# A change to a kernel

A Trainium2 kernel in raw Bass. Each change is traced through the code before it is run; then its result is given, and at the end why.

## The inputs

From the reference program:

~~~python
kernel_name = 'mk_adj_resnorm_d1_adj_r2_044b35'
_drawn_inputs = setup_inputs
def setup_inputs(seed: int=0):
    np.random.seed(seed)
    _w = jnp.asarray
    def _rec_inputs():
        import jax
        import jax.numpy as jnp
        _gk = jax.random.key(seed)
        x = -0.0005207 + 1.001 * jax.random.normal(jax.random.fold_in(_gk, 1), (4096, 128), jnp.float32)
        _a = jax.random.bernoulli(jax.random.fold_in(_gk, 2), 0.00390625, (4096, 4096))
        adj = _a.astype(jnp.int32)
        return (x, adj)
    x, adj = _rec_inputs()
    def _L0_gnn_setup():
        import jax, jax.numpy as jnp
        import numpy as np
        N = 4096
        IN_F = 128
        OUT_F = 128
        ALPHA = 0.2
        NEG_INF = -1000000000000.0
        def _xavier(key, shape, gain=1.414):
            fan_in, fan_out = (shape[0], shape[1])
            bound = gain * np.sqrt(6.0 / (fan_in + fan_out))
            return jax.random.uniform(key, shape, jnp.float32, -bound, bound)
        key = jax.random.key(seed)
        k1, k2, k3, k4 = jax.random.split(key, 4)
        inp = jax.random.normal(k1, (N, IN_F), jnp.float32)
        adj = jax.random.randint(k2, (N, N), 0, 2, jnp.int32)
        W = _xavier(k3, (IN_F, OUT_F))
        a = _xavier(k4, (2 * OUT_F, 1))
        return {'inp': inp, 'adj': adj, 'W': W, 'a': a}
    _L0_gnn_all = _L0_gnn_setup()
    _L0_gnn_in = {k: v for k, v in _L0_gnn_all.items() if k in ('W', 'a')}
    del _L0_gnn_all
    return {'x': x, 'adj': adj, 'L0_gnn_W': _L0_gnn_in['W'], 'L0_gnn_a': _L0_gnn_in['a']}
def setup_inputs(seed=0):
    import zlib
    import numpy as np
    out = dict(_drawn_inputs(seed))
    spreads = {}
    factors = {}
    for name, (base, spread) in spreads.items():
        noise = np.random.default_rng([zlib.crc32(name.encode()), seed]).standard_normal(out[name].shape)
        drawn = base * np.exp(spread * noise) if base else spread * noise
        out[name] = jnp.asarray(drawn.astype(out[name].dtype))
    for name, factor in factors.items():
        out[name] = (out[name] * factor).astype(out[name].dtype)
    return out
~~~

## The kernel

This version passes the check below.

~~~python
from contextlib import ExitStack
import numpy as np
import concourse.bass as bass
from concourse import mybir
F32 = mybir.dt.float32
BF16 = mybir.dt.bfloat16
I32 = mybir.dt.int32
ALU = mybir.AluOpType
ACT = mybir.ActivationFunctionType
AX = mybir.AxisListType
P = 128
N = 4096
TILES = 8
ROWS = TILES * P
CHUNKS = N // ROWS
STEPS = N // P
PAIR = 2
UNITS = STEPS // PAIR
ADJ_RING = 4
BODY = ADJ_RING
TURNS = UNITS // BODY
MASK_RING = BODY
P_RING = PAIR * BODY
GROUP = 2
GROUPS = TILES // GROUP
GROUPED = 8
WARMING = 9
HSUM_AT = 5
TOTALS_AT = 7
EXP_AT = 1
RESIDUAL_AT, MOMENTS_AT, RESULT_AT = 3, 4, 6
YW = P + 1
HW = P + 2
YS = 132
BANK = 512
SLOT = 256
ALPHA = 0.2
LIFT = 60.0
CUT = float(np.exp(np.float64(LIFT + 1.0)))
STEEP = 1.0e6
EPS = 1e-5
def gat_layer(nc, x_rows, x_cols, packed, adj, out, r_dram):
    with ExitStack() as ctx:
        def sb(name, shape, dt=F32):
            return ctx.enter_context(nc.sbuf_tensor(name, shape, dt))
        def sem(name):
            return ctx.enter_context(nc.semaphore(name))
        xT = sb("xT", [P, N])
        weights = sb("weights", [P, 3 * P + 4])
        wT, a_sb = weights[:, 0:P], weights[:, P:P + 2]
        w_ext, ident = weights[:, P + 2:2 * P + 4], weights[:, 2 * P + 4:3 * P + 4]
        ones_row = sb("ones_row", [1, P])
        ones_sq = sb("ones_sq", [P, P])
        wa = sb("wa", [P, 2])
        wa1_wide = sb("wa1_wide", [P, P])
        halves = sb("halves", [P, N // 2])
        warm = sb("warm", [P, BANK], BF16)
        table_junk = sb("table_junk", [P, 1])
        x_sum_wide = sb("x_sum_wide", [P, P])
        s2 = sb("s2", [P, STEPS])
        s1 = sb("s1", [P, STEPS])
        r_cols = sb("r_cols", [P, STEPS])
        r_turned_sb = sb("r_turned_sb", [STEPS, P])
        part_max = sb("part_max", [P, 1])
        top_one = sb("top_one", [1, 1])
        q_bias = sb("q_bias", [P, 1])
        f_bias = sb("f_bias", [P, 1])
        q = sb("q", [P, STEPS])
        f = sb("f", [P, STEPS])
        r = sb("r", [P, N])
        h_sum = sb("h_sum", [P, P])
        y = sb("y", [P, STEPS * YS])
        adj_ring = sb("adj_ring", [P, ADJ_RING, PAIR, ROWS], I32)
        mask_ring = sb("mask_ring", [P, MASK_RING, PAIR, ROWS], BF16)
        p_ring = sb("p_ring", [P, P_RING, ROWS])
        x_sb = sb("x_sb", [P, 2, ROWS])
        empty = sb("empty", [P, TILES])
        total = sb("total", [P, TILES])
        scale = sb("scale", [P, TILES])
        num = sb("num", [P, ROWS])
        h_new = sb("h_new", [P, ROWS])
        exp_h = sb("exp_h", [P, ROWS])
        part_sum = sb("part_sum", [P, ROWS])
        resid = sb("resid", [P, ROWS])
        stats = sb("stats", [P, TILES, 6])
        moments = sb("moments", [P, TILES, 2])
        eps_col = sb("eps_col", [P, 1])
        sigm_bias = sb("sigm_bias", [P, 1])
        var_eps = sb("var_eps", [P, TILES])
        power = sb("power", [P, TILES])
        rstd = sb("rstd", [P, TILES])
        res = sb("res", [P, 2, ROWS])
        ps = ctx.enter_context(nc.psum_tensor("ps", [P, 8 * BANK], F32))
        def acc(chunk):
            half = (chunk % 2) * 4 * BANK
            return ps[:, half:half + 4 * BANK].rearrange("p (n c) -> p n c", c=SLOT)
        y3 = y[:, :].rearrange("p (t c) -> p t c", c=YS)
        small_bank = ps[:, 3 * BANK:4 * BANK]
        wa_ps = small_bank[:, 0:2]
        top_ps = small_bank[:, 2:3]
        max_ps = small_bank[0:1, P:2 * P]
        s1_ps = ps[:, 0:ROWS]
        r_turned_ps = ps[0:STEPS, 4 * BANK:4 * BANK + P]
        hsum_ps = ps[:, 5 * BANK:5 * BANK + P]
        warm_ps = ps[:, 0:BANK]
        w_landed = sem("w_landed")
        xT_landed = [sem(f"xT_landed{c}") for c in range(CHUNKS)]
        adj_landed = [sem(f"adj_landed{s}") for s in range(ADJ_RING)]
        x_landed = [sem("x_landed0"), sem("x_landed1")]
        stored = [sem("stored0"), sem("stored1")]
        last_stored = sem("last_stored")
        consts_set = sem("consts_set")
        wa_summed = sem("wa_summed")
        wa_copied = sem("wa_copied")
        wa1_spread = sem("wa1_spread")
        xsum_done = sem("xsum_done")
        xsum_spread = sem("xsum_spread")
        s2_copied = sem("s2_copied")
        part_max_done = sem("part_max_done")
        max_turned = sem("max_turned")
        top_found = sem("top_found")
        top_spread = sem("top_spread")
        bias_ready = sem("bias_ready")
        qf_ready = sem("qf_ready")
        s1_summed = sem("s1_summed")
        s1_copied = sem("s1_copied")
        r_cols_raw = sem("r_cols_raw")
        r_cols_cut = sem("r_cols_cut")
        r_turned = sem("r_turned")
        r_rows_ready = sem("r_rows_ready")
        r_stored = sem("r_stored")
        r_landed = sem("r_landed")
        r_raw = sem("r_raw")
        r_ready = sem("r_ready")
        hsum_summed = sem("hsum_summed")
        hsum_copied = sem("hsum_copied")
        h_summed = sem("h_summed")
        h_copied = [sem("h_copied_even"), sem("h_copied_odd")]
        y_first = sem("y_first")
        y_ready = sem("y_ready")
        warm_set = sem("warm_set")
        wa_set = sem("wa_set")
        first_mask = sem("first_mask")
        mask_ready = sem("mask_ready")
        p_ready = sem("p_ready")
        p_used = sem("p_used")
        last_sums = sem("last_sums")
        empty_found = sem("empty_found")
        total_done = sem("total_done")
        scale_ready = sem("scale_ready")
        num_ready = sem("num_ready")
        h_new_ready = sem("h_new_ready")
        exp_ready = sem("exp_ready")
        part_ready = sem("part_ready")
        resid_ready = sem("resid_ready")
        stats_ready = sem("stats_ready")
        moments_ready = sem("moments_ready")
        var_ready = sem("var_ready")
        rstd_ready = sem("rstd_ready")
        res_ready = sem("res_ready")
        last_res_ready = sem("last_res_ready")
        block = ctx.enter_context(nc.Block())
        @block.sync
        def _(sp):
            sp.dma_start(weights[:], packed).then_inc(w_landed, 16)
            for c in range(CHUNKS):
                sp.dma_start(xT[:, c * ROWS:(c + 1) * ROWS], x_cols[:, c * ROWS:(c + 1) * ROWS]).then_inc(xT_landed[c], 16)
            for s in range(ADJ_RING):
                sp.dma_start(adj_ring[:, s], adj[s]).then_inc(adj_landed[s], 16)
            with sp.Fori(1, CHUNKS * TURNS) as turn:
                for s in range(BODY):
                    sp.wait_ge(mask_ready, turn * BODY + (s - ADJ_RING + 1))
                    sp.dma_start(adj_ring[:, s], adj[bass.ds(turn * BODY + s, 1)].rearrange("u p k i -> p (u k) i")
                                 ).then_inc(adj_landed[s], 16)
            for g in range(GROUPS):
                cols = slice(g * GROUP * P, (g + 1) * GROUP * P)
                sp.wait_ge(last_res_ready, g + 1)
                sp.dma_start(out[CHUNKS - 1][:, cols], res[:, (CHUNKS - 1) % 2, cols]).then_inc(last_stored, 16)
            sp.wait_ge(last_stored, 16 * GROUPS)
        @block.gpsimd
        def _(pool):
            for c in range(CHUNKS):
                pool.wait_ge(xT_landed[c], 16)
            width = N // 2
            nc.gpsimd.tensor_tensor(halves[:, 0:width], xT[:, 0:width], xT[:, width:N], ALU.add).then_inc(xsum_done, 1)
            folds = 1
            while width > 1:
                width //= 2
                pool.wait_ge(xsum_done, folds)
                nc.gpsimd.tensor_tensor(halves[:, 0:width], halves[:, 0:width], halves[:, width:2 * width], ALU.add
                                        ).then_inc(xsum_done, 1)
                folds += 1
            pool.wait_ge(xsum_done, folds)
            pool.wait_ge(consts_set, 1)
            nc.gpsimd.tensor_scalar(x_sum_wide[:], ones_sq[:], halves[:, 0:1], None, ALU.mult).then_inc(xsum_spread, 1)
            for c in range(2):
                pool.dma_start(x_sb[:, c], x_rows[c]).then_inc(x_landed[c], 16)
            pool.wait_ge(r_rows_ready, 1)
            pool.dma_start(r_dram, r_turned_sb[:]).then_inc(r_stored, 16)
            pool.wait_ge(r_stored, 16)
            r_line = r_dram.rearrange("t p -> (t p)").unsqueeze(0)
            pool.dma_start(r[:, ROWS:N], r_line[:, ROWS:N].broadcast_to([P, N - ROWS])).then_inc(r_landed, 16)
            pool.wait_ge(qf_ready, 2)
            for c in range(1, CHUNKS):
                t = slice(c * TILES, (c + 1) * TILES)
                pool.wait_ge(h_copied[c % 2], c // 2 + 1)
                if c % 2 == 0:
                    pool.wait_ge(part_max_done, 1)
                nc.gpsimd.tensor_tensor(y3[:, t, 0:P], y3[:, t, 0:P],
                                        f[:, t].unsqueeze(2).broadcast_to([P, TILES, P]), ALU.mult).then_inc(y_ready, 1)
            def rows_of(tensor, tiles):
                return tensor[:, tiles[0] * P:(tiles[-1] + 1) * P]
            def new_h(g, before, tiles):
                t = slice(tiles[0], tiles[-1] + 1)
                pool.wait_ge(scale_ready, g + 1)
                pool.wait_ge(num_ready, g + 1)
                if before:
                    pool.wait_ge(resid_ready, before)
                nc.gpsimd.tensor_tensor(rows_of(h_new, tiles).rearrange("p (n c) -> p n c", c=P),
                                        rows_of(num, tiles).rearrange("p (n c) -> p n c", c=P),
                                        scale[:, t].unsqueeze(2).broadcast_to([P, len(tiles), P]), ALU.mult
                                        ).then_inc(h_new_ready, 1)
            def inverse_deviation(g, before, tiles):
                t = slice(tiles[0], tiles[-1] + 1)
                pool.wait_ge(moments_ready, g + 1)
                nc.gpsimd.tensor_scalar(var_eps[:, t], moments[:, t, 1], EPS, None, ALU.add).then_inc(var_ready, 1)
                pool.wait_ge(var_ready, g + 1)
                if before:
                    pool.wait_ge(res_ready, before)
                nc.gpsimd.tensor_tensor(rstd[:, t], var_eps[:, t], power[:, t], ALU.pow).then_inc(rstd_ready, 1)
            for c in range(CHUNKS - 1):
                new_h(c, c, range(TILES))
                pool.wait_ge(part_ready, c + 1)
                if c + 2 < CHUNKS:
                    pool.dma_start(x_sb[:, c % 2], x_rows[c + 2]).then_inc(x_landed[c % 2], 16)
                inverse_deviation(c, c, range(TILES))
                pool.wait_ge(res_ready, c + 1)
                pool.dma_start(out[c], res[:, c % 2]).then_inc(stored[c % 2], 16)
            groups = [range(g * GROUP, (g + 1) * GROUP) for g in range(GROUPS)]
            for g in range(GROUPS + 1):
                if g < GROUPS:
                    new_h(CHUNKS - 1 + g, CHUNKS - 1, groups[g])
                if g >= 1:
                    inverse_deviation(CHUNKS - 2 + g, CHUNKS - 1, groups[g - 1])
            pool.wait_ge(stored[0], 32)
            pool.wait_ge(stored[1], 16)
        @block.scalar
        def _(act):
            act.wait_ge(consts_set, 1)
            nc.scalar.activation(table_junk[:], eps_col[:], ACT.Exp)
            for c in (1, 3):
                act.wait_ge(h_summed, c + 1)
                nc.scalar.copy(y3[:, c * TILES:(c + 1) * TILES, 0:HW], acc(c)[:, :, 0:HW]).then_inc(h_copied[1], 1)
            act.wait_ge(s2_copied, 1)
            act.wait_ge(bias_ready, 2)
            nc.scalar.activation(f[:], s2[:], ACT.Exp, bias=f_bias[:], scale=ALPHA).then_inc(qf_ready, 1)
            act.wait_ge(s1_summed, 1)
            nc.scalar.activation(r[:, 0:ROWS], s1_ps, ACT.Exp, bias=q_bias[:], scale=-(1.0 - ALPHA)).then_inc(r_raw, 1)
            nc.scalar.activation(q[:], s2[:], ACT.Exp, bias=q_bias[:], scale=1.0 - ALPHA).then_inc(qf_ready, 1)
            act.wait_ge(s1_copied, 1)
            nc.scalar.activation(r_cols[:], s1[:], ACT.Exp, bias=q_bias[:], scale=-(1.0 - ALPHA)).then_inc(r_cols_raw, 1)
            def mask(s, landed, count=1):
                act.wait_ge(adj_landed[s], landed)
                nc.scalar.activation(mask_ring[:, s], adj_ring[:, s], ACT.Sigmoid,
                                     bias=sigm_bias[:], scale=STEEP).then_inc(mask_ready, count)
            def exp_of_h(g, before, tiles):
                cols = slice(tiles[0] * P, (tiles[-1] + 1) * P)
                act.wait_ge(h_new_ready, g + 1)
                if before:
                    act.wait_ge(part_ready, before)
                nc.scalar.activation(exp_h[:, cols], h_new[:, cols], ACT.Exp).then_inc(exp_ready, 1)
            for c in range(CHUNKS):
                for s in range(BODY):
                    unit = c * UNITS + s
                    if unit == 0:
                        act.wait_ge(first_mask, 1)
                        continue
                    if unit >= MASK_RING:
                        act.wait_ge(p_ready, PAIR * (unit - MASK_RING + 1))
                    mask(s, 16 * (c * TURNS + 1), 2 if unit == 1 else 1)
                def turn_of_masks(turn, exp_of=None):
                    for s in range(BODY):
                        act.wait_ge(p_ready, turn * (PAIR * BODY) + PAIR * (s - MASK_RING + 1))
                        mask(s, turn * 16 + 16)
                        if exp_of is not None and s == EXP_AT:
                            exp_of_h(exp_of, exp_of, range(TILES))
                if c >= 1:
                    turn_of_masks(c * TURNS + 1, c - 1)
                with act.Fori(c * TURNS + (2 if c >= 1 else 1), (c + 1) * TURNS) as turn:
                    turn_of_masks(turn)
            nc.scalar.activation(table_junk[:], eps_col[:], ACT.Exp)
            for g in range(GROUPS):
                exp_of_h(CHUNKS - 1 + g, CHUNKS - 1, range(g * GROUP, (g + 1) * GROUP))
        @block.vector
        def _(dve):
            nc.vector.memset(warm[:], 0.0).then_inc(warm_set, 1)
            nc.vector.memset(ones_row[:], 1.0)
            nc.vector.memset(power[:], -0.5)
            nc.vector.memset(ones_sq[:], 1.0)
            nc.vector.memset(sigm_bias[:], -0.5 * STEEP)
            nc.vector.memset(eps_col[:], EPS).then_inc(consts_set, 1)
            dve.wait_ge(wa_summed, 1)
            nc.vector.tensor_copy(wa[:], wa_ps).then_inc(wa_copied, 1)
            dve.wait_ge(wa_copied, 1)
            dve.wait_ge(consts_set, 1)
            nc.vector.tensor_copy(w_ext[:, P:HW], wa[:]).then_inc(wa_set, 1)
            nc.vector.tensor_scalar(wa1_wide[:], ones_sq[:], wa[:, 1:2], None, ALU.mult).then_inc(wa1_spread, 1)
            for c in (0, 2):
                dve.wait_ge(h_summed, c + 1)
                nc.vector.tensor_copy(y3[:, c * TILES:(c + 1) * TILES, 0:HW], acc(c)[:, :, 0:HW]).then_inc(h_copied[0], 1)
            dve.wait_ge(adj_landed[0], 16)
            nc.vector.tensor_scalar(mask_ring[:, 0], adj_ring[:, 0], 0.0, None, ALU.is_gt).then_inc(first_mask, 1)
            dve.wait_ge(h_copied[0], 2)
            dve.wait_ge(h_copied[1], 2)
            nc.vector.tensor_copy(s2[:], y3[:, :, P]).then_inc(s2_copied, 1)
            nc.vector.tensor_copy(s1[:], y3[:, :, YW]).then_inc(s1_copied, 1)
            dve.wait_ge(s2_copied, 1)
            nc.vector.reduce_max(part_max[:], s2[:], AX.X).then_inc(part_max_done, 1)
            dve.wait_ge(max_turned, 1)
            nc.vector.reduce_max(top_one[:], max_ps, AX.X).then_inc(top_found, 1)
            dve.wait_ge(top_spread, 1)
            nc.vector.tensor_scalar(q_bias[:], top_ps, -(1.0 - ALPHA), LIFT, ALU.mult, ALU.add).then_inc(bias_ready, 1)
            nc.vector.tensor_scalar(f_bias[:], top_ps, -ALPHA, None, ALU.mult).then_inc(bias_ready, 1)
            dve.wait_ge(qf_ready, 1)
            nc.vector.tensor_tensor(y3[:, 0:TILES, 0:P], y3[:, 0:TILES, 0:P],
                                    f[:, 0:TILES].unsqueeze(2).broadcast_to([P, TILES, P]), ALU.mult).then_inc(y_first, 1)
            nc.vector.tensor_copy(y3[:, :, P], f[:]).then_inc(y_first, 1)
            dve.wait_ge(r_raw, 1)
            nc.vector.tensor_scalar(r[:, 0:ROWS], r[:, 0:ROWS], CUT, None, ALU.min).then_inc(r_ready, 1)
            dve.wait_ge(r_cols_raw, 1)
            nc.vector.tensor_scalar(r_cols[:], r_cols[:], CUT, None, ALU.min).then_inc(r_cols_cut, 1)
            def weigh(rows, k, q_col):
                m = mask_ring[:, (k // PAIR) % MASK_RING, k % PAIR]
                nc.vector.scalar_tensor_tensor(p_ring[:, k % P_RING], rows, q_col, m, ALU.max, ALU.mult).then_inc(p_ready, 1)
            def totals(c, g, before, tiles):
                a = acc(c)
                t = slice(tiles[0], tiles[-1] + 1)
                nc.vector.tensor_scalar(empty[:, t], a[:, t, P], 0.0, None, ALU.is_equal).then_inc(empty_found, 1)
                dve.wait_ge(empty_found, g + 1)
                nc.vector.scalar_tensor_tensor(total[:, t], empty[:, t], float(N), a[:, t, P], ALU.mult, ALU.add
                                               ).then_inc(total_done, 1)
                dve.wait_ge(total_done, g + 1)
                nc.vector.reciprocal(scale[:, t], total[:, t]).then_inc(scale_ready, 1)
                dve.wait_ge(hsum_copied, 1)
                if before:
                    dve.wait_ge(h_new_ready, before)
                for n in tiles:
                    u = nc.vector.scalar_tensor_tensor(num[:, n * P:(n + 1) * P], h_sum[:], empty[:, n:n + 1], a[:, n, 0:P],
                                                       ALU.mult, ALU.add)
                u.then_inc(num_ready, 1)
            def residual(g, c, tiles):
                cols = slice(tiles[0] * P, (tiles[-1] + 1) * P)
                dve.wait_ge(exp_ready, g + 1)
                dve.wait_ge(x_landed[c % 2], 16 * (c // 2 + 1))
                nc.vector.scalar_tensor_tensor(part_sum[:, cols], exp_h[:, cols], 1.0, x_sb[:, c % 2, cols], ALU.min, ALU.add
                                               ).then_inc(part_ready, 1)
                dve.wait_ge(part_ready, g + 1)
                nc.vector.scalar_tensor_tensor(resid[:, cols], h_new[:, cols], 0.0, part_sum[:, cols], ALU.max, ALU.add
                                               ).then_inc(resid_ready, 1)
            def row_moments(g, tiles):
                dve.wait_ge(resid_ready, g + 1)
                for n in tiles:
                    u = nc.vector.bn_stats(stats[:, n], resid[:, n * P:(n + 1) * P])
                u.then_inc(stats_ready, 1)
                dve.wait_ge(stats_ready, g + 1)
                for n in tiles:
                    u = nc.vector.bn_aggr(moments[:, n], stats[:, n])
                u.then_inc(moments_ready, 1)
            def normalise(c, tiles):
                for n in tiles:
                    cols = slice(n * P, (n + 1) * P)
                    u = nc.vector.tensor_scalar(res[:, c % 2, cols], resid[:, cols], moments[:, n, 0:1], rstd[:, n:n + 1],
                                                ALU.subtract, ALU.mult)
                return u
            for c in range(CHUNKS):
                rows = r[:, c * ROWS:(c + 1) * ROWS]
                if c == 1:
                    dve.wait_ge(r_landed, 16)
                if c == 0:
                    dve.wait_ge(r_ready, 1)
                    dve.wait_ge(qf_ready, 2)
                for k in range(PAIR * BODY):
                    step = c * STEPS + k
                    if step == 0:
                        dve.wait_ge(first_mask, 1)
                    elif step % PAIR == 0:
                        dve.wait_ge(mask_ready, step // PAIR + 1)
                    if step >= P_RING:
                        dve.wait_ge(p_used, step - P_RING + 1)
                    weigh(rows, k, q[:, k:k + 1])
                    if step == 1:
                        dve.wait_ge(r_turned, 1)
                        nc.vector.tensor_copy(r_turned_sb[:], r_turned_ps).then_inc(r_rows_ready, 1)
                    if c == 0 and k == 7:
                        dve.wait_ge(hsum_summed, 1)
                        nc.vector.tensor_copy(h_sum[:], hsum_ps).then_inc(hsum_copied, 1)
                    if c >= 1 and k == TOTALS_AT:
                        dve.wait_ge(p_used, c * STEPS)
                        totals(c - 1, c - 1, c - 1, range(TILES))
                def turn_of_steps(turn, between):
                    for k in range(PAIR * BODY):
                        if k % PAIR == 0:
                            dve.wait_ge(mask_ready, turn * BODY + (c * UNITS + k // PAIR + 1))
                        dve.wait_ge(p_used, turn * (PAIR * BODY) + (c * STEPS + k - P_RING + 1))
                        weigh(rows, k, q[:, bass.ds(turn * (PAIR * BODY) + k, 1)])
                        if between:
                            between(k)
                def last_stages(k):
                    if k == RESIDUAL_AT:
                        residual(c - 1, c - 1, range(TILES))
                    if k == MOMENTS_AT:
                        row_moments(c - 1, range(TILES))
                    if k == RESULT_AT:
                        dve.wait_ge(rstd_ready, c)
                        if c - 1 >= 2:
                            dve.wait_ge(stored[(c - 1) % 2], 16 * ((c - 1) // 2))
                        normalise(c - 1, range(TILES)).then_inc(res_ready, 1)
                if c >= 1:
                    turn_of_steps(1, last_stages)
                with dve.Fori(2 if c >= 1 else 1, TURNS) as turn:
                    turn_of_steps(turn, None)
            c = CHUNKS - 1
            groups = [range(g * GROUP, (g + 1) * GROUP) for g in range(GROUPS)]
            for g in range(GROUPS + 2):
                if g < GROUPS:
                    dve.wait_ge(last_sums, g + 1)
                    totals(c, c + g, c, groups[g])
                if 1 <= g <= GROUPS:
                    residual(c + g - 1, c, groups[g - 1])
                    row_moments(c + g - 1, groups[g - 1])
                if g >= 2:
                    dve.wait_ge(rstd_ready, c + g - 1)
                    if g == 2:
                        dve.wait_ge(stored[c % 2], 16)
                    normalise(c, groups[g - 2]).then_inc(last_res_ready, 1)
        @block.tensor
        def _(pe):
            pe.wait_ge(warm_set, 1)
            for _ in range(WARMING):
                nc.tensor.matmul(warm_ps, warm[:, 0:P], warm[:], start=True, stop=True)
            pe.wait_ge(w_landed, 16)
            nc.tensor.matmul(wa_ps, wT, a_sb, start=True, stop=True).then_inc(wa_summed, 1)
            for _ in range(2):
                nc.tensor.matmul(warm_ps, warm[:, 0:P], warm[:], start=True, stop=True)
            pe.wait_ge(wa_set, 1)
            for c in range(CHUNKS):
                pe.wait_ge(xT_landed[c], 16)
                if c >= 2:
                    pe.wait_ge(h_copied[c % 2], 1)
                for n in range(TILES):
                    t = c * TILES + n
                    m = nc.tensor.matmul(acc(c)[:, n, 0:HW], xT[:, t * P:(t + 1) * P], w_ext, start=True, stop=True)
                m.then_inc(h_summed, 1)
            pe.wait_ge(wa1_spread, 1)
            pe.wait_ge(h_copied[0], 2)
            for half in range(ROWS // BANK):
                cols = slice(half * BANK, (half + 1) * BANK)
                m = nc.tensor.matmul(s1_ps[:, cols], wa1_wide[:], xT[:, cols], start=True, stop=True)
            m.then_inc(s1_summed, 1)
            pe.wait_ge(part_max_done, 1)
            nc.tensor.transpose(max_ps, part_max[:], ident).then_inc(max_turned, 1)
            pe.wait_ge(consts_set, 1)
            pe.wait_ge(top_found, 1)
            nc.tensor.matmul(top_ps, ones_row[:], top_one[:], start=True, stop=True).then_inc(top_spread, 1)
            pe.wait_ge(r_cols_cut, 1)
            nc.tensor.transpose(r_turned_ps, r_cols[:], ident).then_inc(r_turned, 1)
            def add_up(c, k, tiles, y_tile, first):
                for n in tiles:
                    m = nc.tensor.matmul(acc(c)[:, n, 0:YW], p_ring[:, k % P_RING, n * P:(n + 1) * P], y_tile,
                                         start=(first and n % 2 == 0), stop=True, skip_group_check=True)
                return m
            for c in range(CHUNKS):
                if c == 1:
                    pe.wait_ge(hsum_copied, 1)
                if c >= 2:
                    pe.wait_ge(num_ready, c - 1)
                for k in range(PAIR * BODY):
                    if c == 0 and k == 0:
                        pe.wait_ge(y_first, 2)
                        pe.wait_ge(bias_ready, 2)
                        pe.wait_ge(r_raw, 1)
                    pe.wait_ge(p_ready, c * STEPS + k + 1)
                    add_up(c, k, range(TILES), y3[:, k, 0:YW], k == 0).then_inc(p_used, 1)
                    if c == 0 and k == HSUM_AT:
                        pe.wait_ge(xsum_spread, 1)
                        nc.tensor.matmul(hsum_ps, x_sum_wide[:], w_ext[:, 0:P], start=True, stop=True
                                         ).then_inc(hsum_summed, 1)
                if c == 0:
                    pe.wait_ge(y_ready, CHUNKS - 1)
                turns = TURNS - 1 if c == CHUNKS - 1 else TURNS
                with pe.Fori(1, turns) as turn:
                    for k in range(PAIR * BODY):
                        pe.wait_ge(p_ready, turn * (PAIR * BODY) + (c * STEPS + k + 1))
                        add_up(c, k, range(TILES), y[:, bass.ds(turn * (PAIR * BODY * YS) + k * YS, YW)], False
                               ).then_inc(p_used, 1)
            c = CHUNKS - 1
            for k in range(STEPS - PAIR * BODY, STEPS - GROUPED):
                pe.wait_ge(p_ready, c * STEPS + k + 1)
                add_up(c, k, range(TILES), y3[:, k, 0:YW], False).then_inc(p_used, 1)
            for g in range(GROUPS):
                for k in range(STEPS - GROUPED, STEPS):
                    if g == 0:
                        pe.wait_ge(p_ready, c * STEPS + k + 1)
                    m = add_up(c, k, range(g * GROUP, (g + 1) * GROUP), y3[:, k, 0:YW], False)
                m.then_inc(last_sums, 1)
def kernel(x, adj, L0_gnn_W, L0_gnn_a):
    import concourse.bacc as bacc
    from concourse.bass_utils import run_bass_kernel_spmd
    x, adj, W, a = (np.asarray(v) for v in (x, adj, L0_gnn_W, L0_gnn_a))
    v = adj.reshape(CHUNKS, P, TILES, CHUNKS, P, TILES // PAIR, PAIR)
    v = np.ascontiguousarray(v.transpose(0, 3, 5, 4, 6, 2, 1)).reshape(CHUNKS * UNITS, P, PAIR, ROWS)
    arrays = {
        "x_rows": x.reshape(CHUNKS, P, ROWS),
        "x_cols": np.ascontiguousarray(x.reshape(CHUNKS, P, TILES, P).transpose(3, 0, 2, 1)).reshape(P, N),
        "packed": np.concatenate([W.T, a.reshape(2, P)[::-1].T, W, np.zeros((P, 2), np.float32), np.eye(P, dtype=np.float32)], axis=1),
        "adj": v,
    }
    nc = bacc.Bacc("TRN2", target_bir_lowering=False, num_devices=1)
    aps = [nc.dram_tensor(n, list(v.shape), mybir.dt.from_np(v.dtype), kind="ExternalInput").ap() for n, v in arrays.items()]
    out = nc.dram_tensor("out", [CHUNKS, P, ROWS], F32, kind="ExternalOutput").ap()
    r_dram = nc.dram_tensor("r_dram", [STEPS, P], F32, kind="Internal").ap()
    gat_layer(nc, *aps, out, r_dram)
    result = run_bass_kernel_spmd(nc, [arrays], core_ids=[0])
    return result.results[0]["out"].reshape(N, P)
~~~

## The check

Each version is built for the chip and then run in the instruction-level simulator with its race detector on. The run must end, and the outputs must be finite and agree with the reference within bounds. A version can fail by a data race, a semaphore race, a deadlock, NaN or inf, wrong values, a read of memory that it has not written, or a refusal by the build. The simulator fills memory that was never written with NaN and refuses most reads of bytes that still belong to an earlier tile. The race detector takes semaphore waits and drains, with what follows from them, as order. Queue order serves between TensorE's matmuls and transposes, except in the row-tile case below; on another engine it does not order a compute instruction's write after an earlier compute instruction's read, whatever the distance. It also counts as data races, when nothing orders them, two engines on one PSUM bank and 32-partition quadrant, reads included; two matmuls from different row tiles of one tiling mode into one bank and quadrant; and two Pool instructions in which different Q7 cores both read or both write the same 16 partitions, the cores being counted from each operand's start partition. A wait on an engine's compute instruction covers its earlier compute instructions. Most reads of SBUF or PSUM bytes last written under another tensor's name are refused, padding included.

## Change 1, to the kernel above

~~~diff
--- before.py
+++ after.py
@@ -12,6 +12,7 @@
 N = 4096
 TILES = 8
 ROWS = TILES * P
+HALF = ROWS // 2
 CHUNKS = N // ROWS
 STEPS = N // P
 PAIR = 2
@@ -143,6 +144,7 @@
         first_mask = sem("first_mask")
         mask_ready = sem("mask_ready")
         p_ready = sem("p_ready")
+        half_ready = sem("half_ready")
         p_used = sem("p_used")
         last_sums = sem("last_sums")
         empty_found = sem("empty_found")
@@ -197,17 +199,18 @@
                 pool.dma_start(x_sb[:, c], x_rows[c]).then_inc(x_landed[c], 16)
             pool.wait_ge(r_rows_ready, 1)
             pool.dma_start(r_dram, r_turned_sb[:]).then_inc(r_stored, 16)
-            pool.wait_ge(r_stored, 16)
-            r_line = r_dram.rearrange("t p -> (t p)").unsqueeze(0)
-            pool.dma_start(r[:, ROWS:N], r_line[:, ROWS:N].broadcast_to([P, N - ROWS])).then_inc(r_landed, 16)
             pool.wait_ge(qf_ready, 2)
             for c in range(1, CHUNKS):
                 t = slice(c * TILES, (c + 1) * TILES)
                 pool.wait_ge(h_copied[c % 2], c // 2 + 1)
-                if c % 2 == 0:
-                    pool.wait_ge(part_max_done, 1)
                 nc.gpsimd.tensor_tensor(y3[:, t, 0:P], y3[:, t, 0:P],
                                         f[:, t].unsqueeze(2).broadcast_to([P, TILES, P]), ALU.mult).then_inc(y_ready, 1)
+                if c == 1:
+                    pool.wait_ge(r_stored, 16)
+                    r_line = r_dram.rearrange("t p -> (t p)").unsqueeze(0)
+                    pool.dma_start(r[:, ROWS:N], r_line[:, ROWS:N].broadcast_to([P, N - ROWS])).then_inc(r_landed, 16)
+            for c in range(2):
+                pool.dma_start(x_sb[:, c], x_rows[c]).then_inc(x_landed[c], 16)
             def rows_of(tensor, tiles):
                 return tensor[:, tiles[0] * P:(tiles[-1] + 1) * P]
             def new_h(g, before, tiles):
@@ -254,9 +257,11 @@
             act.wait_ge(s2_copied, 1)
             act.wait_ge(bias_ready, 2)
             nc.scalar.activation(f[:], s2[:], ACT.Exp, bias=f_bias[:], scale=ALPHA).then_inc(qf_ready, 1)
+            nc.scalar.activation(q[:], s2[:], ACT.Exp, bias=q_bias[:], scale=1.0 - ALPHA).then_inc(qf_ready, 1)
             act.wait_ge(s1_summed, 1)
-            nc.scalar.activation(r[:, 0:ROWS], s1_ps, ACT.Exp, bias=q_bias[:], scale=-(1.0 - ALPHA)).then_inc(r_raw, 1)
-            nc.scalar.activation(q[:], s2[:], ACT.Exp, bias=q_bias[:], scale=1.0 - ALPHA).then_inc(qf_ready, 1)
+            for half in range(2):
+                cols = slice(half * HALF, (half + 1) * HALF)
+                nc.scalar.activation(r[:, cols], s1_ps[:, cols], ACT.Exp, bias=q_bias[:], scale=-(1.0 - ALPHA)).then_inc(r_raw, 1)
             act.wait_ge(s1_copied, 1)
             nc.scalar.activation(r_cols[:], s1[:], ACT.Exp, bias=q_bias[:], scale=-(1.0 - ALPHA)).then_inc(r_cols_raw, 1)
             def mask(s, landed, count=1):
@@ -321,17 +326,28 @@
             dve.wait_ge(top_spread, 1)
             nc.vector.tensor_scalar(q_bias[:], top_ps, -(1.0 - ALPHA), LIFT, ALU.mult, ALU.add).then_inc(bias_ready, 1)
             nc.vector.tensor_scalar(f_bias[:], top_ps, -ALPHA, None, ALU.mult).then_inc(bias_ready, 1)
-            dve.wait_ge(qf_ready, 1)
-            nc.vector.tensor_tensor(y3[:, 0:TILES, 0:P], y3[:, 0:TILES, 0:P],
-                                    f[:, 0:TILES].unsqueeze(2).broadcast_to([P, TILES, P]), ALU.mult).then_inc(y_first, 1)
-            nc.vector.tensor_copy(y3[:, :, P], f[:]).then_inc(y_first, 1)
-            dve.wait_ge(r_raw, 1)
-            nc.vector.tensor_scalar(r[:, 0:ROWS], r[:, 0:ROWS], CUT, None, ALU.min).then_inc(r_ready, 1)
-            dve.wait_ge(r_cols_raw, 1)
-            nc.vector.tensor_scalar(r_cols[:], r_cols[:], CUT, None, ALU.min).then_inc(r_cols_cut, 1)
             def weigh(rows, k, q_col):
                 m = mask_ring[:, (k // PAIR) % MASK_RING, k % PAIR]
                 nc.vector.scalar_tensor_tensor(p_ring[:, k % P_RING], rows, q_col, m, ALU.max, ALU.mult).then_inc(p_ready, 1)
+            def first_y(tiles):
+                nc.vector.tensor_tensor(y3[:, tiles, 0:P], y3[:, tiles, 0:P],
+                                        f[:, tiles].unsqueeze(2).broadcast_to([P, tiles.stop - tiles.start, P]), ALU.mult
+                                        ).then_inc(y_first, 1)
+            dve.wait_ge(s1_copied, 1)
+            dve.wait_ge(qf_ready, 2)
+            nc.vector.tensor_copy(y3[:, :, P], f[:]).then_inc(y_first, 1)
+            first_y(slice(0, 1))
+            dve.wait_ge(first_mask, 1)
+            for half in range(2):
+                cols = slice(half * HALF, (half + 1) * HALF)
+                dve.wait_ge(r_raw, half + 1)
+                nc.vector.tensor_scalar(r[:, cols], r[:, cols], CUT, None, ALU.min).then_inc(r_ready, 1)
+                dve.wait_ge(r_ready, half + 1)
+                nc.vector.scalar_tensor_tensor(p_ring[:, 0, cols], r[:, cols], q[:, 0:1], mask_ring[:, 0, 0, cols],
+                                               ALU.max, ALU.mult).then_inc((half_ready, p_ready)[half], 1)
+            first_y(slice(1, TILES))
+            dve.wait_ge(r_cols_raw, 1)
+            nc.vector.tensor_scalar(r_cols[:], r_cols[:], CUT, None, ALU.min).then_inc(r_cols_cut, 1)
             def totals(c, g, before, tiles):
                 a = acc(c)
                 t = slice(tiles[0], tiles[-1] + 1)
@@ -376,14 +392,11 @@
                 rows = r[:, c * ROWS:(c + 1) * ROWS]
                 if c == 1:
                     dve.wait_ge(r_landed, 16)
-                if c == 0:
-                    dve.wait_ge(r_ready, 1)
-                    dve.wait_ge(qf_ready, 2)
                 for k in range(PAIR * BODY):
                     step = c * STEPS + k
                     if step == 0:
-                        dve.wait_ge(first_mask, 1)
-                    elif step % PAIR == 0:
+                        continue
+                    if step % PAIR == 0:
                         dve.wait_ge(mask_ready, step // PAIR + 1)
                     if step >= P_RING:
                         dve.wait_ge(p_used, step - P_RING + 1)
@@ -391,9 +404,6 @@
                     if step == 1:
                         dve.wait_ge(r_turned, 1)
                         nc.vector.tensor_copy(r_turned_sb[:], r_turned_ps).then_inc(r_rows_ready, 1)
-                    if c == 0 and k == 7:
-                        dve.wait_ge(hsum_summed, 1)
-                        nc.vector.tensor_copy(h_sum[:], hsum_ps).then_inc(hsum_copied, 1)
                     if c >= 1 and k == TOTALS_AT:
                         dve.wait_ge(p_used, c * STEPS)
                         totals(c - 1, c - 1, c - 1, range(TILES))
@@ -419,6 +429,9 @@
                     turn_of_steps(1, last_stages)
                 with dve.Fori(2 if c >= 1 else 1, TURNS) as turn:
                     turn_of_steps(turn, None)
+                if c == 0:
+                    dve.wait_ge(hsum_summed, 1)
+                    nc.vector.tensor_copy(h_sum[:], hsum_ps).then_inc(hsum_copied, 1)
             c = CHUNKS - 1
             groups = [range(g * GROUP, (g + 1) * GROUP) for g in range(GROUPS)]
             for g in range(GROUPS + 2):
@@ -475,12 +488,18 @@
                 if c >= 2:
                     pe.wait_ge(num_ready, c - 1)
                 for k in range(PAIR * BODY):
+                    tiles = range(TILES)
                     if c == 0 and k == 0:
                         pe.wait_ge(y_first, 2)
                         pe.wait_ge(bias_ready, 2)
-                        pe.wait_ge(r_raw, 1)
+                        pe.wait_ge(r_raw, 2)
+                        pe.wait_ge(half_ready, 1)
+                        add_up(c, k, range(TILES // 2), y3[:, k, 0:YW], True)
+                        tiles = range(TILES // 2, TILES)
+                    if c == 0 and k == 1:
+                        pe.wait_ge(y_first, 3)
                     pe.wait_ge(p_ready, c * STEPS + k + 1)
-                    add_up(c, k, range(TILES), y3[:, k, 0:YW], k == 0).then_inc(p_used, 1)
+                    add_up(c, k, tiles, y3[:, k, 0:YW], k == 0).then_inc(p_used, 1)
                     if c == 0 and k == HSUM_AT:
                         pe.wait_ge(xsum_spread, 1)
                         nc.tensor.matmul(hsum_ps, x_sum_wide[:], w_ext[:, 0:P], start=True, stop=True
~~~

### Trace

1. Hunks, in diff order.
 - `HALF = ROWS // 2` = 512 columns, and a new semaphore `half_ready`.
 - Pool: the `r` broadcast and its `r_stored` wait move behind the c=1 scaling of `y3`. The `part_max_done` wait goes. A loop of two `x_sb` loads with `x_landed` increments is added.
 - Scalar: `q` precedes `r`. `r[:, 0:ROWS]` comes in two halves, so `r_raw` reaches 2.
 - Vector prologue: column P of `y3` first, then `first_y` on tile 0, then per half cut and weigh into `p_ring` slot 0, then `first_y` on tiles 1..7, then the `r_cols` cut. `y_first` reaches 3 and `r_ready` 2.
 - Vector loop: step 0 is skipped, and the `h_sum` copy moves behind chunk 0's Fori.
 - Tensor: step 0 is split into tiles 0-3 after `half_ready` and tiles 4-7 after `p_ready`. Step 1 waits for `y_first` 3.

2. Pool, moved broadcast. `r_rows_ready` is raised by Vector after step 1. Pool stores `r_dram`, waits `qf_ready` 2 and `h_copied[1]` 1, scales tiles 8..15, then waits `r_stored` 16 and issues the broadcast. The DRAM read is behind the full completion count. Vector reads `r[:, 1024:2048]` at c=1 after `r_landed` 16. Ordered.

3. Removed `part_max_done` wait. Does anything still need it at c=2? Pool writes `y3[:, 16:24, 0:P]`, filled by Vector's even copy, and `h_copied[0]` is awaited to 2. Vector's s2 and s1 copies read only columns 128 and 129. The reduction reads `s2`, not `y3`. No shared bytes remain. `f` is read after `qf_ready` 2.

4. Scalar halves. `s1_ps` covers banks 0 and 1. Half 0 reads bank 0 and half 1 bank 1, both after `s1_summed`. Tensor overwrites them at step 0 after `pe.wait_ge(r_raw, 2)`. `q` reads `s2` and `q_bias`, covered by `s2_copied` 1 and `bias_ready` 2. Legal operands throughout.

5. Vector prologue. The column P write follows `s1_copied` 1, which covers the earlier s2 copy too, and `qf_ready` 2 covers `f` and `q`. `first_y(slice(0,1))` is [128,1,128], and the broadcast shape `tiles.stop - tiles.start` = 1 matches. Each half waits `r_raw` h+1, cuts, waits `r_ready` h+1, then weighs into `p_ring[:, 0, cols]` with `mask_ring[:, 0, 0, cols]`, after `first_mask` 1. The second half increments `p_ready` to 1, so later counts keep their values: step 1 raises it to 2. Step 1 reads all of `r[:, 0:1024]`, cut under `r_ready` 2.

6. Tensor step 0. Tiles 0-3 read slot 0 columns 0..511 after `half_ready` 1, and Vector is then writing columns 512..1023: disjoint. `y3[:, 0, 0:129]` needs the column P copy and `first_y(0)`, which are `y_first` 2. Tiles 4-7 follow `p_ready` 1. With `start` on even n, banks 0..3 each get one clearing matmul, as before (two 256-column slots per bank). The `p_used` increment on tile 7 covers all eight. Step 1 reads `y3[:, 1]` after `y_first` 3. `bias_ready` 2 keeps Vector's reads of bank 3 ahead of the matmuls.

7. Can the new order deadlock? Tensor waits `r_cols_cut` ahead of step 0. Vector reaches that cut without waiting for any step of Tensor's. Vector at step 1 waits `r_turned`, which Tensor issues next. Chunk 0's Fori on Vector needs `p_used` up to 24. Tensor supplies it once `y_ready` is 3, and Pool's path there from the first `x_sb` loads on needs only `r_rows_ready`, `r_stored`, `h_copied` and `qf_ready`.

8. Moved `h_sum` copy. Tensor asks for `hsum_copied` only at c=1, and Vector gives it after its step 31 without needing chunk 1. The bank 5 read ends before accumulation in banks 4..7. The copy of `r_turned_ps` in bank 4 is earlier on Vector and is covered as well. No cycle.

9. The added `x_sb` loop. Was the old one removed? The hunk's first context line is `pool.dma_start(x_sb[:, c], x_rows[c]).then_inc(x_landed[c], 16)`, without a minus sign, and its `for c in range(2):` stands above the hunk. The old count agrees: 3 context, 3 removed, 4 context, 2 removed, 2 context and 3 context make 17. Both loops therefore exist: Pool loads `x_sb[:, 0]` and `x_sb[:, 1]` twice.

10. Is the first load ordered before the second? Between them Pool waits `r_rows_ready`, `qf_ready`, `h_copied` and `r_stored`. None of these follows from `x_landed`, whose only waiter is Vector's `residual`, first in chunk 1's second turn. The Trainium skill, in "DMA: Bandwidth & Descriptors", says that two DMAs through the same queue or engine are not ordered and that only the full completion semaphore orders them. Two writes of `x_sb[:, 0]`, 4096 bytes in each of 128 partitions, are unordered: a write-write race, present on every schedule.

11. Later effects. `residual` for chunk 0 waits `x_landed[0]` 16, although two loads now raise it to 32. The count can be met by either load, or by parts of both, so the second may still be writing while Vector reads. After `part_ready` 1 Pool loads `x_rows[2]` into the same slot, while chunk 2's wait is for 32, already met by the duplicates: stale x would be possible there. The values written by the duplicates are identical, so chunks 0 and 1 would come out right numerically.

12. Ranking. The duplicate loads meet in the preamble, before any wait on `x_landed` is reached, so the unordered writes come first. The `x_landed` wait follows in chunk 1, and stale x in chunk 2 after that. The split step 0 and the moved copies close. The forecast is a data race on `x_sb`, with a semaphore race as the nearest alternative.

Verdict before the run: it fails with a data race (chance of passing: 4 in 100).

### Result

The version failed with a data race.

~~~text
RaceCondition: Single-core race (core 0)
READ(x_sb) without proper synchronization with prior op WRITE(x_sb) that updates x_landed0 to 32, but this READ only waited on x_landed0 >= 16. The prior op is SDMA packets on SWDGE queue 0 (qPoolDynamic) engines 0,1,2,3,4,5,6,7,8,9,10,11,12,13,14,15 (#4 on engine 0).
Prior Instruction I-160 :  PL DMACopy out=[dt.float32@x_sb_set:[[2048, 128], [1, 1024]]] in=[dt.float32@x_rows_set:[[1024, 128], [1, 1024]]] queue=qPoolDynamic mode=Copy oob_is_err=True cce_op=AluOpType.bypass single_packet=False ant_dge_precooked=False  update:S[x_landed0]+=16
Current Instruction I-685 : DVE TensorScalarPtr wait:S[x_landed0]>=16 out=[dt.float32@part_sum_set:[[1024, 128], [1, 1024]]] in=[dt.float32@exp_h_set:[[1024, 128], [1, 1024]], 1, dt.float32@x_sb_set:[[2048, 128], [1, 1024]]] op0=AluOpType.min reverse0=False op1=AluOpType.add reverse1=False apply_transpose=False is_tensor_scalar_addr=False is_scalar_tensor_tensor=True is_tensor_tensor_scan=False negate_second_output=False  update:S[part_ready]++1
~~~

## Trying a fix

Steps 9 and 11 found it. I-160 is the second load of `x_sb[:, 0]`, raising `x_landed0` to 32; I-685 is `residual` for chunk 0, which waits for 16. The earlier Pool loop must go, since the change moves the loads behind the `r` broadcast.

~~~diff
--- before.py
+++ after.py
@@ -196,6 +196,4 @@
             pool.wait_ge(consts_set, 1)
             nc.gpsimd.tensor_scalar(x_sum_wide[:], ones_sq[:], halves[:, 0:1], None, ALU.mult).then_inc(xsum_spread, 1)
-            for c in range(2):
-                pool.dma_start(x_sb[:, c], x_rows[c]).then_inc(x_landed[c], 16)
             pool.wait_ge(r_rows_ready, 1)
             pool.dma_start(r_dram, r_turned_sb[:]).then_inc(r_stored, 16)
~~~

Each `x_sb` slot then has one initial load, so `x_landed` 16 covers it and 32 is reached only by the chunk 2 or 3 load, which follows `part_ready`. The remaining loop waits on nothing that needs `x_landed`, so no cycle arises. The main risk is a hidden fault after I-685; the split step 0 ran before it, and the moved `h_sum` copy is guarded by `hsum_copied`. Chance of passing: 93 in 100.

The patched version passed the check.

The pass confirms the cause and shows that no second fault was hidden behind it in the simulator; the patched version was not run on a chip. The patch cures the fault and adds no order: one early load per slot is left, in the place that the change gave it. Nothing of the change is given up. Deleting the added loop instead would cure it too, but would leave the loads where they stood before.

## Why change 1 failed

A wait for at least a count covers a DMA only if that count cannot be reached without the DMA's full 16. The Trainium skill's DMA page gives this rule. Before the change each `x_landed` semaphore had one load ahead of `part_ready`, so 16 could mean only that load, and 32 only the one that Pool issues after `part_ready`.

On a chip the reported pair carries the same bytes of `x_rows[0]`, so that read alone would get right values. The surplus 16 is worse: chunk 2's wait for 32 no longer covers the load of `x_rows[2]`. The Trainium skill's DMA page orders DMAs only by full completion counts and warns about in-flight DMAs sharing a semaphore. The load has about two chunks of time to land, so stale x is possible but unlikely (not run).

The trace in hindsight. Step 9 decided it: the context line without a minus sign, recounted to 17 old lines, shows both loops. Step 11 then found the pair that was reported.

Step 12 is false in "so the unordered writes come first": the check reported a write against a read in `residual`, and no write-write pair. Step 10's "a write-write race, present on every schedule" is false too. Step 10 looked only for a wait that follows from `x_landed` and missed what `r_stored` orders. Between the two loads Pool waits for `r_stored` 16. All 16 engines post an increment for that store, and each increment lands only after its engine's earlier writes, the first `x_sb` load's among them. The first load has thus landed before the second is issued. For the same reason step 11's "The count can be met by either load, or by parts of both" is false: the first load alone meets 16, and it is the second that may still be writing while Vector reads.

Step 11's semaphore hazard and stale x in chunk 2 are absent from the patched version, where each slot has a single early load. The pass there also bears out, for the simulator, what steps 3 to 8 say of the dropped `part_max_done` wait, the split step 0 and the moved `h_sum` copy, all of which the patched version keeps.

To carry over. When a change moves a DMA load, check that the old issue is really removed, and recount the semaphore: a duplicate that adds 16 makes every later threshold on that semaphore cover one load too few.
